# Redistribution of the threshold-compare tiles among the Vector, GpSimd and Scalar engines

A Trainium2 kernel in raw Bass, reviewed for correctness before it was run.

## The reference

~~~python
import numpy as np
import jax
import jax.numpy as jnp
def _softmax(x, axis=-1):
    return jax.nn.softmax(x, axis=axis)
def _gelu(x):
    return jax.nn.gelu(x, approximate=True)
def _silu(x):
    return jax.nn.silu(x)
def _sigmoid(x):
    return jax.nn.sigmoid(x)
def _layernorm(x, axis=-1, eps=1e-05):
    m = jnp.mean(x, axis=axis, keepdims=True)
    v = jnp.var(x, axis=axis, keepdims=True)
    return (x - m) / jnp.sqrt(v + eps)
def _scatter_add(tgt, idx, src, axis=0):
    return tgt.at[idx].add(src)
def _segment_sum(src, seg, n):
    return jax.ops.segment_sum(src, seg, n)
kernel_name = 'mk_adj_resnorm_d1_adj_r2_20b569'
def setup_inputs(seed: int=0):
    np.random.seed(seed)
    _w = jnp.asarray
    def _rec_inputs():
        import jax
        import jax.numpy as jnp
        _gk = jax.random.key(seed)
        x = 0.0002141 + 1 * jax.random.normal(jax.random.fold_in(_gk, 1), (8192, 128), jnp.float32)
        _a = jax.random.bernoulli(jax.random.fold_in(_gk, 2), 0.000976562, (8192, 8192))
        _a = jnp.logical_or(_a, jnp.swapaxes(_a, -1, -2))
        _a = jnp.logical_or(_a, jnp.eye(8192, dtype=bool))
        adj = _a.astype(jnp.int32)
        return (x, adj)
    x, adj = _rec_inputs()
    def _L0_gnn_setup():
        import jax, jax.numpy as jnp
        import numpy as np
        N, IN_DIM, OUT_DIM, K = (3072, 128, 32, 4)
        NEG_SLOPE = 0.2
        key = jax.random.key(seed)
        k1, k2, k3, k4 = jax.random.split(key, 4)
        h = jax.random.normal(k1, (N, IN_DIM), dtype=jnp.float32)
        adj = jax.random.randint(k2, (N, N), 0, 2, dtype=jnp.int32)
        W = jax.random.normal(k3, (OUT_DIM * K, IN_DIM), dtype=jnp.float32) * (1.414 / np.sqrt(IN_DIM))
        a = jax.random.normal(k4, (K, 2 * OUT_DIM), dtype=jnp.float32) * (1.414 / np.sqrt(OUT_DIM))
        return {'h': h, 'adj': adj, 'W': W, 'a': a}
    _L0_gnn_all = _L0_gnn_setup()
    _L0_gnn_in = {k: v for k, v in _L0_gnn_all.items() if k in ('W', 'a')}
    del _L0_gnn_all
    return {'x': x, 'adj': adj, 'L0_gnn_W': _L0_gnn_in['W'], 'L0_gnn_a': _L0_gnn_in['a']}
def reference(x, adj, L0_gnn_W, L0_gnn_a):
    import jax
    import jax.numpy as jnp
    def _L0_gnn_ref(h, adj, W, a):
        import jax, jax.numpy as jnp
        import numpy as np
        N, IN_DIM, OUT_DIM, K = (3072, 128, 32, 4)
        NEG_SLOPE = 0.2
        n = h.shape[0]
        Wh = (h @ W.T).reshape(n, K, OUT_DIM).transpose(1, 0, 2)
        a1 = a[:, :OUT_DIM]
        a2 = a[:, OUT_DIM:]
        score_src = jnp.einsum('knd,kd->kn', Wh, a1)[:, :, None]
        score_dst = jnp.einsum('knd,kd->kn', Wh, a2)[:, None, :]
        e = jax.nn.leaky_relu(score_src + score_dst, NEG_SLOPE)
        e = jnp.where((adj == 0)[None, :, :], -jnp.inf, e)
        alpha = jax.nn.softmax(e, axis=-1)
        alpha = jnp.nan_to_num(alpha, nan=0.0)
        h_prime = jnp.einsum('kij,kjd->kid', alpha, Wh)
        return h_prime.transpose(1, 0, 2).reshape(n, K * OUT_DIM)
    x = _layernorm(x + _L0_gnn_ref(x, adj, L0_gnn_W, L0_gnn_a), axis=-1)
    return x
_drawn_inputs = setup_inputs
def setup_inputs(seed=0):
    import zlib
    import numpy as np
    out = dict(_drawn_inputs(seed))
    spreads = {}
    factors = {}
    for name, (base, spread) in spreads.items():
        noise = np.random.default_rng([zlib.crc32(name.encode()), seed]).standard_normal(out[name].shape)
        drawn = base * np.exp(spread * noise) if base else spread * noise
        out[name] = jnp.asarray(drawn.astype(out[name].dtype))
    for name, factor in factors.items():
        out[name] = (out[name] * factor).astype(out[name].dtype)
    return out
~~~

## The kernel before

This version passed the check below.

~~~python
from contextlib import ExitStack
import concourse.bass as bass
from concourse import mybir
def gat_layernorm(nc, x, adj, W, a, out):
    fp32, bf16, fp16, i32 = mybir.dt.float32, mybir.dt.bfloat16, mybir.dt.float16, mybir.dt.int32
    u8, i8, fp8 = mybir.dt.uint8, mybir.dt.int8, mybir.dt.float8e4
    ALU = mybir.AluOpType
    ACT = mybir.ActivationFunctionType
    AX = mybir.AxisListType
    P = 128
    N, D_IN = x.shape
    HEADS, D_OUT = a.shape[0], a.shape[1] // 2
    D_ALL = HEADS * D_OUT
    SLOPE, EPS = 0.2, 1e-5
    STEEP = 2.0 ** 40
    EXPONENT_BITS = 0x7F800000
    TINY = 1e-37
    ONES = 0x01010101
    U, E = 2, 2
    IB = U * E
    ROWS = IB * P
    GROUPS = N // ROWS
    QUADS = N // ROWS
    JB = N // P
    TJ = 4
    NW = 4
    XT = N // ROWS
    NA = 4
    N8 = 2
    NS = 4
    NL = 2
    WORDS = ROWS * IB // 4
    HC = D_OUT + 1
    BP, FP = 3, 2
    BC, FC = BP * HC, FP * HC
    CH = BC + FC
    CHUNKS = IB * HEADS
    PER_BANK = 512 // CH
    BANKS = -(-CHUNKS // PER_BANK)
    USED = PER_BANK * CH
    PC = D_ALL + 2 * HEADS
    DVE_TILES = [(n, 3) for n in range(IB)] + [(3, 2), (3, 1)]
    POOL_TILES = []
    ACT_TILES = [(n, h) for n in range(IB) for h in range(HEADS) if (n, h) not in DVE_TILES + POOL_TILES]
    ctx = ExitStack()
    with ctx:
        def sb(name, shape, dt):
            return ctx.enter_context(nc.sbuf_tensor(name, shape, dt))
        def sem(name):
            return ctx.enter_context(nc.semaphore(name))
        G_words = sb("G", [P, JB, HEADS * BC], bf16)
        G = G_words[:, :, :].rearrange("p j (h s c) -> p j h s c", h=HEADS, s=BP)
        F = sb("F", [P, JB, HEADS, FP, HC], fp16)
        s_all = sb("s_all", [P, 2, HEADS, ROWS], fp32)
        adj_t = sb("adj_t", [P, NA, IB, ROWS], i32)
        edge = sb("edge", [P, N8, IB, ROWS], i8)
        step = sb("step", [P, NS, HEADS, WORDS], i32)
        rest = sb("rest", [P, NL, HEADS, WORDS], i32)
        xr = sb("xr", [P, 2, IB, D_IN], fp32)
        res, y = xr[:, 0], xr[:, 1]
        edge16 = edge[:, :, :, :].bitcast(bf16)
        step_u8, step_f8, rest_f8 = (
            t[:, :, :, :].bitcast(dt).rearrange("p n h (u i e) -> p n h u i e", u=U, e=E)
            for t, dt in ((step, u8), (step, fp8), (rest, fp8)))
        S_words = step[:, :, :, :].rearrange("p n h w -> p (n h w)").bitcast(fp32)
        w_sb, identf, proj = S_words[:, 0:D_IN], S_words[:, D_IN:D_IN + P], S_words[:, D_IN + P:D_IN + P + PC]
        a_blk = sb("a_blk", [P, 2 * HEADS], fp32)
        identb = sb("identb", [P, P], bf16)
        zeros = sb("zeros", [P, 2], bf16)
        s_row = S_words[0:HEADS, D_IN + P + PC:D_IN + P + PC + 2 * ROWS].rearrange("p (n r) -> p n r", n=2)
        sd = sb("sd", [P, JB, 2 * HEADS], fp32)
        d_steep, d_neg = sd[:, :, 0:HEADS], sd[:, :, HEADS:2 * HEADS]
        Bv, Fv = (s_all[:, 1, h, 0:JB * HEADS].rearrange("p (j h) -> p j h", h=HEADS) for h in range(2))
        alpha = sb("alpha", [P, JB, HEADS], fp32)
        beta = sb("beta", [P, JB, HEADS], fp32)
        d_part = sb("d_part", [P, HEADS], fp32)
        d_max = sb("d_max", [P, HEADS], fp32)
        wh_part = sb("wh_part", [P, 2 * XT], fp32)
        wh_big = sb("wh_big", [P, 2], fp32)
        sigma = sb("sigma", [P, 2], fp32)
        late = sb("late", [P, CHUNKS * CH], fp32)
        WIDE = TJ * HEADS * 2 * HC
        in_S = D_IN + P + PC + 2 * ROWS
        wide = [part.rearrange("p (t h k c) -> p t h k c", t=TJ, h=HEADS, k=2)
                for start, words in ((0, late), (in_S, S_words))
                for part in (words[:, start + n * WIDE:start + (n + 1) * WIDE] for n in range(NW // 2))]
        xT = late[:, 0:2 * ROWS].rearrange("p (n r) -> p n r", n=2)
        acc_sb = late[:, :].rearrange("p (k c) -> p k c", c=CH)
        rden = sb("rden", [P, IB, HEADS], fp32)
        stats = sb("stats", [P, IB, 6], fp32)
        mv = sb("mv", [P, IB, 2], fp32)
        rstd = sb("rstd", [P, IB], fp32)
        eps_t = sb("eps_t", [P, 1], fp32)
        half_t = sb("half_t", [P, IB], fp32)
        Wh = G_words[:, :, :].bitcast(fp32)[:, :, 0:D_ALL]
        bank = [ctx.enter_context(nc.psum_tensor(f"bank{n}", [P, 512], fp32)) for n in range(8)]
        acc, tr, sp = bank[0:BANKS], bank[BANKS:8], bank[BANKS - 2:BANKS]
        edgeT16 = [t[:, :].bitcast(bf16).rearrange("p (u i) -> p u i", u=U) for t in tr]
        edgeT = [t[:, :].bitcast(i32).unsqueeze(1).to_broadcast([P, HEADS, WORDS]) for t in tr]
        sT = nc.dram_tensor("sT_scratch", [HEADS, N], fp32, kind="Internal").ap()
        x_v = x.rearrange("(t u p e) f -> t p u e f", u=U, p=P, e=E)
        o_v = out.rearrange("(t u p e) f -> t p u e f", u=U, p=P, e=E)
        adj_v = adj.rearrange("(g u p e) (q n) -> g q p u e n", u=U, p=P, e=E, n=ROWS)
        sT_v = sT.rearrange("h (t n) -> t h n", n=ROWS)
        def blocks(t):
            return t.rearrange("p (u e) f -> p u e f", u=U)
        consts_set = sem("consts_set")
        w_loaded = sem("w_loaded")
        x_loaded = [sem(f"x_loaded{n}") for n in range(2)]
        xT_psum = sem("xT_psum")
        xT_copied = sem("xT_copied")
        wT_psum = sem("wT_psum")
        proj_set = sem("proj_set")
        wh_psum = sem("wh_psum")
        wh_copied = sem("wh_copied")
        s_copied = sem("s_copied")
        s_stored = sem("s_stored")
        s_loaded = [sem(f"s_loaded{n}") for n in range(2)]
        d_part_set = sem("d_part_set")
        d_max_set = sem("d_max_set")
        args_set = sem("args_set")
        exps_set = sem("exps_set")
        wide_set = sem("wide_set")
        part_set = sem("part_set")
        f_set = sem("f_set")
        rest1_set = sem("rest1_set")
        rest2_set = sem("rest2_set")
        adj_loaded = [sem(f"adj_loaded{n}") for n in range(NA)]
        edge_set = sem("edge_set")
        transposed = sem("transposed")
        act_compared = sem("act_compared")
        dve_compared = sem("dve_compared")
        pool_compared = sem("pool_compared")
        step_set = sem("step_set")
        step_taken = sem("step_taken")
        rest_set = sem("rest_set")
        rest_done = sem("rest_done")
        acc_done = sem("acc_done")
        acc_dve = sem("acc_dve")
        acc_act = sem("acc_act")
        res_loaded = sem("res_loaded")
        var_set = sem("var_set")
        rstd_set = sem("rstd_set")
        y_set = sem("y_set")
        stored = sem("stored")
        dve_chain = sem("dve_chain")
        def chunks_of(b):
            return min(PER_BANK, CHUNKS - b * PER_BANK)
        def quad_no(g, q):
            return g * QUADS + q
        def at(eng, n):
            return n if isinstance(n, int) else eng.snap(n)
        block = ctx.enter_context(nc.Block())
        LEAD = 4
        def done(n):
            return n + LEAD
        @block.sync
        def _(sync):
            sync.sem_inc(stored, 16 * LEAD)
            sync.sem_inc(s_stored, 16 * LEAD)
            sync.dma_start(w_sb, W[:, :]).then_inc(w_loaded, 16)
            sync.wait_ge(consts_set, 1)
            for h in range(HEADS):
                for side in range(2):
                    sync.dma_start(a_blk[h * D_OUT:(h + 1) * D_OUT, side * HEADS + h:side * HEADS + h + 1],
                                   a[h:h + 1, side * D_OUT:(side + 1) * D_OUT].rearrange("o n -> n o")
                                   ).then_inc(w_loaded, 16)
            def x_tile(t, n, waits):
                if waits:
                    sync.wait_ge(xT_psum, t - 1)
                sync.dma_start(blocks(xr[:, n]), x_v[t]).then_inc(x_loaded[n], 16)
            def s_store(t, n):
                sync.wait_ge(s_copied, done(t + 1))
                sync.dma_start(sT_v[t], s_row[:, n]).then_inc(s_stored, 16)
            x_tile(0, 0, False)
            x_tile(1, 1, False)
            with sync.Fori(0, XT // 2 - 1) as u:
                t = 2 * u
                for n in range(2):
                    x_tile(t + n + 2, n, True)
                    s_store(t + n, n)
            for n in range(2):
                s_store(XT - 2 + n, n)
            sync.wait_ge(s_stored, 16 * done(XT))
            def load_s(g, n):
                src = sT_v[g].unsqueeze(0).to_broadcast([P, HEADS, ROWS])
                sync.dma_start(s_all[:, n], src).then_inc(s_loaded[n], 16)
            def load_adj(g, q):
                sync.wait_ge(edge_set, done(at(sync, quad_no(g, q) - NA + 1)))
                for u in range(U):
                    sync.dma_start(adj_t[:, q % NA, u * E:(u + 1) * E], adj_v[g, q, :, u]).then_inc(adj_loaded[q % NA], 16)
            CLOSED = 13
            def group(g, n, first=False, last=False):
                for q in range(QUADS):
                    load_adj(g, q)
                    if q == CLOSED:
                        if first:
                            sync.wait_ge(part_set, done(3 * (JB // TJ)))
                        else:
                            sync.wait_ge(y_set, done(g))
                            sync.dma_start(o_v[g - 1], blocks(y)).then_inc(stored, 16)
                        if not last:
                            load_s(g + 1, 1 - n)
                        sync.dma_start(blocks(res), x_v[g]).then_inc(res_loaded, 16)
            load_s(0, 0)
            group(0, 0, first=True)
            with sync.Fori(0, GROUPS // 2 - 1) as u:
                g = 2 * u + 1
                group(g, 1)
                group(g + 1, 0)
            group(GROUPS - 1, 1, last=True)
            sync.wait_ge(y_set, done(GROUPS))
            sync.dma_start(o_v[GROUPS - 1], blocks(y)).then_inc(stored, 16)
            sync.wait_ge(stored, 16 * done(GROUPS))
        @block.gpsimd
        def _(pool):
            pool.sem_inc(edge_set, LEAD)
            nc.gpsimd.memset(a_blk[:, :], 0.0)
            nc.gpsimd.memset(zeros[:, :], 0.0)
            nc.gpsimd.memset(eps_t[:, :], EPS)
            nc.gpsimd.memset(half_t[:, :], -0.5)
            nc.gpsimd.memset(identb[:, :], 0.0)
            nc.gpsimd.memset(identf, 0.0).then_inc(consts_set, 1)
            pool.wait_ge(consts_set, 1)
            nc.gpsimd.affine_select(out=identb[:, :], in_=identb[:, :], compare_op=ALU.not_equal, fill=1.0,
                                    base=0, pattern=[[-1, P]], channel_multiplier=1).then_inc(consts_set, 1)
            nc.gpsimd.affine_select(out=identf, in_=identf, compare_op=ALU.not_equal, fill=1.0,
                                    base=0, pattern=[[-1, P]], channel_multiplier=1).then_inc(consts_set, 1)
            pool.wait_ge(d_part_set, 1)
            nc.gpsimd.partition_all_reduce(d_max[:, :], d_part[:, :], P, bass.bass_isa.ReduceOp.max).then_inc(d_max_set, 1)
            pool.wait_ge(d_part_set, 2)
            nc.gpsimd.partition_all_reduce(wh_big[:, 1:2], wh_big[:, 0:1], P, bass.bass_isa.ReduceOp.max).then_inc(d_max_set, 1)
            with pool.Fori(0, JB // TJ // NW) as u:
                m = NW * u
                for n in range(NW):
                    pool.wait_ge(part_set, done(3 * m + NW + n + 1))
                    nc.gpsimd.tensor_tensor(wide[n][:, :, :, 0], wide[n][:, :, :, 0], G[:, bass.ds((m + n) * TJ, TJ), :, 1, :],
                                            ALU.subtract).then_inc(rest2_set, 1)
            def take_edges(k):
                pool.wait_ge(adj_loaded[k % NA], 16 * U * (k // NA + 1))
                if k >= N8:
                    pool.wait_ge(transposed, k - N8 + 1)
                nc.gpsimd.tensor_scalar(edge[:, k % N8], adj_t[:, k % NA], 1.0, -1.0, ALU.min, ALU.max).then_inc(edge_set, 1)
            def inverse_deviation(g):
                pool.wait_ge(var_set, g + 1)
                nc.gpsimd.tensor_tensor(rstd[:, :], mv[:, :, 1], half_t[:, :], ALU.pow).then_inc(rstd_set, 1)
            for k in range(N8):
                take_edges(k)
            for g in range(GROUPS):
                if POOL_TILES:
                    pool.wait_ge(s_loaded[g % 2], 16 * (g // 2 + 1))
                for q in range(QUADS):
                    k = quad_no(g, q)
                    if POOL_TILES:
                        if k >= NS:
                            pool.wait_ge(rest_done, k - NS + 1)
                        for n, h in POOL_TILES:
                            last = nc.gpsimd.tensor_scalar(step_u8[:, k % NS, h, n // E, :, n % E], s_all[:, g % 2, h],
                                                           d_neg[:, q * IB + n, h:h + 1], None, ALU.is_ge)
                        last.then_inc(pool_compared, 1)
                    if k + N8 < GROUPS * QUADS:
                        if DVE_TILES:
                            pool.wait_ge(dve_compared, k + 1)
                        take_edges(k + N8)
                    if q == 9 and g > 0:
                        inverse_deviation(g - 1)
            inverse_deviation(GROUPS - 1)
        @block.scalar
        def _(act):
            for ready in (part_set, xT_copied, s_copied, acc_act):
                act.sem_inc(ready, LEAD)
            act.wait_ge(wT_psum, 1)
            nc.scalar.copy(proj, sp[0][:, 0:PC]).then_inc(proj_set, 1)
            with act.Fori(0, XT // 2) as u:
                t = 2 * u
                for n in range(2):
                    act.wait_ge(xT_psum, t + n + 1)
                    if n == 0:
                        act.wait_ge(wh_psum, done(t))
                    nc.scalar.copy(xT[:, n], tr[n][:, :]).then_inc(xT_copied, 1)
                for n in range(2):
                    act.wait_ge(wh_psum, done(t + n + 1))
                    act.wait_ge(s_stored, 16 * done(t))
                    nc.scalar.copy(s_row[:, n], sp[n][0:HEADS, :]).then_inc(s_copied, 1)
            act.wait_ge(args_set, 1)
            nc.scalar.activation(Bv[:, :, :], Bv[:, :, :], ACT.Exp)
            nc.scalar.activation(Fv[:, :, :], Fv[:, :, :], ACT.Exp, scale=SLOPE)
            nc.scalar.activation(alpha[:, :, :], alpha[:, :, :], ACT.Exp)
            nc.scalar.activation(beta[:, :, :], beta[:, :, :], ACT.Exp).then_inc(exps_set, 1)
            with act.Fori(0, JB // TJ // NW) as u:
                m = NW * u
                for part, ready in ((0, wide_set), (1, rest1_set), (2, rest2_set)):
                    for n in range(NW):
                        act.wait_ge(ready, m + n + 1)
                        blk = bass.ds((m + n) * TJ, TJ)
                        last = nc.scalar.copy(G[:, blk, :, part, :], wide[n][:, :, :, 0])
                        if part == 0:
                            last = nc.scalar.activation(F[:, blk, :, 0, :], wide[n][:, :, :, 1], ACT.Copy,
                                                        scale=sigma[:, 0:1])
                        last.then_inc(part_set, 1)
            act.wait_ge(part_set, done(3 * (JB // TJ)))
            act.wait_ge(f_set, JB // TJ)
            def take_sums(g):
                act.wait_ge(acc_done, g + 1)
                act.wait_ge(y_set, done(g))
                for b in range(BANKS // 2, BANKS):
                    n_ch = chunks_of(b)
                    nc.scalar.copy(late[:, b * USED:b * USED + n_ch * CH], acc[b][:, 0:n_ch * CH]).then_inc(acc_act, 1)
            def group(g, n, first=False):
                act.wait_ge(s_loaded[n], 8 * (g + 2 - n))
                for q in range(QUADS):
                    if not first or q >= NS:
                        act.wait_ge(rest_done, at(act, quad_no(g, q) - NS + 1))
                    for b, h in ACT_TILES:
                        last = nc.scalar.activation(step_u8[:, q % NS, h, b // E, :, b % E], s_all[:, n, h], ACT.Sigmoid,
                                                    scale=STEEP, bias=d_steep[:, q * IB + b, h:h + 1])
                    last.then_inc(act_compared, 1)
                    if q == 1 and not first:
                        take_sums(g - 1)
            group(0, 0, first=True)
            with act.Fori(0, GROUPS // 2 - 1) as u:
                g = 2 * u + 1
                group(g, 1)
                group(g + 1, 0)
            group(GROUPS - 1, 1)
            take_sums(GROUPS - 1)
        @block.vector
        def _(dve):
            links = [0]
            def link(ins):
                links[0] += 1
                ins.then_inc(dve_chain, 1)
                return links[0]
            for ready in (wh_copied, acc_dve, y_set):
                dve.sem_inc(ready, LEAD)
            with dve.Fori(0, XT // 2) as u:
                t = 2 * u
                for n in range(2):
                    dve.wait_ge(wh_psum, done(t + n + 1))
                    for half in range(2):
                        src = acc[2 * n + half][:, 0:2 * PC].rearrange("p (b c) -> p b c", b=2)
                        blk = bass.ds((t + n) * IB + 2 * half, 2)
                        nc.vector.tensor_copy(Wh[:, blk, :], src[:, :, 0:D_ALL])
                        nc.vector.tensor_reduce(wh_part[:, bass.ds(2 * (t + n) + half, 1)], src[:, :, 0:D_ALL], AX.XY,
                                                ALU.max, apply_absolute_value=True)
                        nc.vector.tensor_copy(sd[:, blk, :], src[:, :, D_ALL:PC]).then_inc(wh_copied, 1)
            dve.wait_ge(wh_copied, done(2 * XT))
            s_c, d_c = sd[:, :, 0:HEADS], sd[:, :, HEADS:2 * HEADS]
            nc.vector.tensor_reduce(d_part[:, :], d_c.rearrange("p j h -> p h j"), AX.X, ALU.max).then_inc(d_part_set, 1)
            dve.wait_ge(dve_chain, link(nc.vector.tensor_reduce(wh_big[:, 0:1], wh_part[:, :], AX.X, ALU.max)))
            nc.vector.tensor_scalar(wh_big[:, 0:1], wh_big[:, 0:1], 1.0, None, ALU.max).then_inc(d_part_set, 1)
            dve.wait_ge(d_max_set, 1)
            D_b = d_max[:, :].unsqueeze(1).to_broadcast([P, JB, HEADS])
            nc.vector.tensor_tensor(Bv[:, :, :], d_c, D_b, ALU.subtract)
            nc.vector.tensor_tensor(Fv[:, :, :], d_c, D_b, ALU.subtract)
            dve.wait_ge(dve_chain, link(nc.vector.tensor_tensor(alpha[:, :, :], s_c, D_b, ALU.add)))
            dve.wait_ge(dve_chain, link(nc.vector.scalar_tensor_tensor(
                beta[:, :, :], alpha[:, :, :], SLOPE, alpha[:, :, :], ALU.mult, ALU.max)))
            zs = late[:, 0:JB * HEADS].rearrange("p (j h) -> p j h", h=HEADS)
            dve.wait_ge(dve_chain, link(nc.vector.tensor_tensor(zs, alpha[:, :, :], beta[:, :, :], ALU.subtract)))
            dve.wait_ge(dve_chain, link(nc.vector.scalar_tensor_tensor(
                beta[:, :, :], alpha[:, :, :], SLOPE, beta[:, :, :], ALU.mult, ALU.subtract)))
            dve.wait_ge(dve_chain, link(nc.vector.tensor_scalar(d_steep, d_neg, STEEP, None, ALU.mult)))
            nc.vector.tensor_scalar(d_neg, d_neg, -1.0, None, ALU.mult)
            nc.vector.tensor_copy(alpha[:, :, :], zs).then_inc(args_set, 1)
            dve.wait_ge(d_max_set, 2)
            dve.wait_ge(dve_chain, link(nc.vector.tensor_scalar(
                sigma[:, 0:1].bitcast(i32), wh_big[:, 1:2].bitcast(i32), EXPONENT_BITS, None, ALU.bitwise_and)))
            dve.wait_ge(dve_chain, link(nc.vector.tensor_scalar(sigma[:, 1:2], sigma[:, 0:1], 2.0 ** -14, None, ALU.mult)))
            dve.wait_ge(dve_chain, link(nc.vector.reciprocal(sigma[:, 0:1], sigma[:, 1:2])))
            dve.wait_ge(exps_set, 1)
            nc.vector.tensor_scalar(beta[:, :, :], beta[:, :, :], sigma[:, 1:2], None, ALU.mult)
            def weigh(m, n):
                blk = bass.ds((m + n) * TJ, TJ)
                wh = Wh[:, blk, :].rearrange("p j (h c) -> p j h c", h=HEADS)
                for k, v in enumerate((Bv, Fv)):
                    vb = v[:, blk, :]
                    nc.vector.tensor_copy(wide[n][:, :, :, k, D_OUT], vb)
                    last = nc.vector.tensor_tensor(wide[n][:, :, :, k, 0:D_OUT], wh,
                                                   vb.unsqueeze(3).to_broadcast([P, TJ, HEADS, D_OUT]), ALU.mult)
                last.then_inc(wide_set, 1)
            dve.wait_ge(args_set, 1)
            with dve.Fori(0, JB // TJ // NW) as u:
                m = NW * u
                for n in range(NW):
                    dve.wait_ge(part_set, done(3 * m - NW + n + 1))
                    weigh(m, n)
                for n in range(NW):
                    dve.wait_ge(part_set, done(3 * m + n + 1))
                    blk = bass.ds((m + n) * TJ, TJ)
                    for t in range(TJ):
                        last = nc.vector.scalar_tensor_tensor(
                            F[:, (m + n) * TJ + t, :, 1, :], wide[n][:, t, :, 1], sigma[:, 0:1],
                            F[:, (m + n) * TJ + t, :, 0, :], ALU.mult, ALU.subtract)
                    last.then_inc(f_set, 1)
                    nc.vector.tensor_tensor(wide[n][:, :, :, 0], wide[n][:, :, :, 0], G[:, blk, :, 0, :],
                                            ALU.subtract).then_inc(rest1_set, 1)
            dve.wait_ge(part_set, done(3 * (JB // TJ)))
            dve.wait_ge(f_set, JB // TJ)
            def compare(g, q, n, waits=True):
                if DVE_TILES:
                    if q == 0:
                        dve.wait_ge(s_loaded[n], 8 * (g + 2 - n))
                    if waits:
                        dve.wait_ge(rest_done, at(dve, quad_no(g, q) - NS + 1))
                    for b, h in DVE_TILES:
                        last = nc.vector.tensor_scalar(step_u8[:, q % NS, h, b // E, :, b % E], s_all[:, n, h],
                                                       d_neg[:, q * IB + b, h:h + 1], None, ALU.is_ge)
                    last.then_inc(dve_compared, 1)
            def take_step(g, q):
                nth = at(dve, quad_no(g, q) + 1)
                dve.wait_ge(transposed, nth)
                dve.wait_ge(act_compared, nth)
                if POOL_TILES:
                    dve.wait_ge(pool_compared, nth)
                if DVE_TILES:
                    dve.wait_ge(dve_compared, nth)
                nc.vector.tensor_tensor(step[:, q % NS], step[:, q % NS], edgeT[q % 2],
                                        ALU.bitwise_and).then_inc(step_set, 1)
            def take_rest(g, q, waits=True):
                nth = at(dve, quad_no(g, q) + 1)
                dve.wait_ge(step_set, nth)
                if waits:
                    dve.wait_ge(rest_done, at(dve, quad_no(g, q) - NL + 1))
                nc.vector.scalar_tensor_tensor(rest[:, q % NL], step[:, q % NS], ONES, edgeT[q % 2],
                                               ALU.bitwise_xor, ALU.bitwise_and).then_inc(rest_set, 1)
            CHAIN0, CHAIN_STEP = links[0], 10
            def finish(g):
                got = [0]
                def then(ins):
                    got[0] += 1
                    ins.then_inc(dve_chain, 1)
                def wait_last():
                    dve.wait_ge(dve_chain, CHAIN0 + g * CHAIN_STEP + got[0])
                rows = bass.ds(g * IB, IB)
                def per_row(v, width):
                    return v.rearrange("p b h -> p (b h)").unsqueeze(2).to_broadcast([P, CHUNKS, width])
                top, low = acc_sb[:, :, 0:HC], acc_sb[:, :, BC:BC + HC]
                dve.wait_ge(acc_act, done((g + 1) * (BANKS - BANKS // 2)))
                dve.wait_ge(acc_dve, done((g + 1) * (BANKS // 2)))
                nc.vector.tensor_tensor(low, low, acc_sb[:, :, BC + HC:CH], ALU.add)
                then(nc.vector.tensor_tensor(top, top, acc_sb[:, :, HC:2 * HC], ALU.add))
                yield
                wait_last()
                then(nc.vector.tensor_tensor(top, top, acc_sb[:, :, 2 * HC:BC], ALU.add))
                yield
                wait_last()
                nc.vector.tensor_tensor(low, low, per_row(beta[:, rows, :], HC), ALU.mult)
                then(nc.vector.tensor_tensor(top, top, per_row(alpha[:, rows, :], HC), ALU.mult))
                yield
                wait_last()
                then(nc.vector.tensor_tensor(top, top, low, ALU.add))
                yield
                wait_last()
                then(nc.vector.tensor_scalar(rden[:, :, :], top[:, :, D_OUT].rearrange("p (b h) -> p b h", h=HEADS),
                                             TINY, None, ALU.max))
                yield
                wait_last()
                then(nc.vector.reciprocal(rden[:, :, :], rden[:, :, :]))
                yield
                wait_last()
                dve.wait_ge(stored, 16 * done(g))
                then(nc.vector.tensor_tensor(y.rearrange("p b (h c) -> p (b h) c", h=HEADS), top[:, :, 0:D_OUT],
                                             per_row(rden[:, :, :], D_OUT), ALU.mult))
                yield
                wait_last()
                dve.wait_ge(res_loaded, 16 * g + 16)
                then(nc.vector.tensor_tensor(y, y, res, ALU.add))
                yield
                wait_last()
                for b in range(IB):
                    last = nc.vector.bn_stats(stats[:, b], y[:, b])
                then(last)
                wait_last()
                yield
                for b in range(IB):
                    last = nc.vector.bn_aggr(mv[:, b], stats[:, b])
                then(last)
                yield
                wait_last()
                assert got[0] == CHAIN_STEP
                nc.vector.tensor_scalar(mv[:, :, 1], mv[:, :, 1], EPS, None, ALU.add).then_inc(var_set, 1)
                for _ in range(4):
                    yield
                dve.wait_ge(rstd_set, g + 1)
                for b in range(IB):
                    last = nc.vector.tensor_scalar(y[:, b], y[:, b], mv[:, b, 0:1], rstd[:, b:b + 1],
                                                   ALU.subtract, ALU.mult)
                last.then_inc(y_set, 1)
            def take_sums(g):
                dve.wait_ge(acc_done, g + 1)
                for b in range(BANKS // 2):
                    nc.vector.tensor_copy(late[:, b * USED:(b + 1) * USED], acc[b][:, 0:USED]).then_inc(acc_dve, 1)
            def group(g, n, first=False, last=False):
                closing = iter(()) if first else finish(g - 1)
                for q in range(QUADS):
                    take_step(g, q)
                    if q + 1 < QUADS:
                        compare(g, q + 1, n, waits=not first or q + 1 >= NS)
                    elif not last:
                        compare(g + 1, 0, 1 - n)
                    if q == 0 and not first:
                        take_sums(g - 1)
                    elif q > 0:
                        next(closing, None)
                    take_rest(g, q, waits=not first or q >= NL)
                    if q > 0:
                        next(closing, None)
                for _ in closing:
                    pass
            compare(0, 0, 0, waits=False)
            group(0, 0, first=True)
            with dve.Fori(0, GROUPS // 2 - 1) as u:
                g = 2 * u + 1
                group(g, 1)
                group(g + 1, 0)
            group(GROUPS - 1, 1, last=True)
            take_sums(GROUPS - 1)
            for _ in finish(GROUPS - 1):
                pass
        @block.tensor
        def _(pe):
            pe.sem_inc(wh_psum, LEAD)
            pe.wait_ge(consts_set, 3)
            pe.wait_ge(w_loaded, 16 * (1 + 2 * HEADS))
            nc.tensor.transpose(sp[0][:, 0:P], w_sb, identf)
            nc.tensor.matmul(sp[0][:, P:PC], w_sb, a_blk[:, :], start=True, stop=True).then_inc(wT_psum, 1)
            pe.wait_ge(proj_set, 1)
            with pe.Fori(0, XT // 2) as u:
                t = 2 * u
                for n in range(2):
                    pe.wait_ge(x_loaded[n], 8 * t + 16)
                    pe.wait_ge(xT_copied, done(t))
                    for b in range(IB):
                        last = nc.tensor.transpose(tr[n][:, b * P:(b + 1) * P], xr[:, n, b], identf)
                    last.then_inc(xT_psum, 1)
                for n in range(2):
                    pe.wait_ge(xT_copied, done(t + n + 1))
                    if n == 0:
                        pe.wait_ge(wh_copied, done(2 * t))
                        pe.wait_ge(s_copied, done(t))
                    for b in range(IB):
                        nc.tensor.matmul(acc[2 * n + b // 2][:, (b % 2) * PC:(b % 2 + 1) * PC],
                                         xT[:, n, b * P:(b + 1) * P], proj, start=True, stop=True)
                    nc.tensor.matmul(sp[n][0:HEADS, :], proj[:, D_ALL:D_ALL + HEADS], xT[:, n],
                                     start=True, stop=True).then_inc(wh_psum, 1)
            def transpose_edges(q):
                for u in range(U):
                    for b in range(IB):
                        last = nc.tensor.transpose(edgeT16[q % 2][:, u, b * P:(b + 1) * P],
                                                   edge16[:, q % N8, b, u * P:(u + 1) * P], identb[:, :])
                last.then_inc(transposed, 1)
            def add_quad(q, matrix, values, width, first):
                for n in range(IB):
                    for h in range(HEADS):
                        for b in range(IB):
                            c = b * HEADS + h
                            col = c % PER_BANK * CH + first
                            last = nc.tensor.matmul(acc[c // PER_BANK][:, col:col + width],
                                                    matrix[:, h, n // E, b * P:(b + 1) * P, n % E],
                                                    values[:, q * IB + n, h].rearrange("p s c -> p (s c)"),
                                                    start=False, stop=False, skip_group_check=True)
                return last
            def open_sums(g):
                pe.wait_ge(acc_dve, done(g * (BANKS // 2)))
                pe.wait_ge(acc_act, done(g * (BANKS - BANKS // 2)))
                for b in range(BANKS):
                    nc.tensor.matmul(acc[b][:, USED:USED + 2], identb[:, :], zeros[:, :], start=True, stop=False,
                                     skip_group_check=True)
            def close_sums():
                for b in range(BANKS):
                    last = nc.tensor.matmul(acc[b][:, USED:USED + 2], identb[:, :], zeros[:, :], start=False, stop=True,
                                            skip_group_check=True)
                last.then_inc(acc_done, 1)
            def group(g, last=False):
                open_sums(g)
                for q in range(QUADS):
                    k = quad_no(g, q)
                    pe.wait_ge(step_set, at(pe, k + 1))
                    pe.sem_inc(step_taken, 1)
                    add_quad(q, step_f8[:, q % NS], G, BC, 0)
                    pe.wait_ge(rest_set, at(pe, k + 1))
                    if q + 2 < QUADS or not last:
                        pe.wait_ge(edge_set, done(at(pe, k + 3)))
                        transpose_edges(q + 2)
                    else:
                        pe.sem_inc(step_taken, 1)
                    add_quad(q, rest_f8[:, q % NL], F, FC, BC).then_inc(rest_done, 1)
                close_sums()
            pe.wait_ge(s_copied, done(XT))
            for k in range(2):
                pe.wait_ge(edge_set, done(k + 1))
                transpose_edges(k)
            pe.wait_ge(part_set, done(3 * (JB // TJ)))
            pe.wait_ge(f_set, JB // TJ)
            with pe.Fori(0, GROUPS - 1) as g:
                group(g)
            group(GROUPS - 1, last=True)
_INS = ["x", "adj", "L0_gnn_W", "L0_gnn_a"]
def kernel(**inputs):
    import numpy as np
    import concourse.bacc as bacc
    from concourse.bass_utils import run_bass_kernel_spmd
    nc = bacc.Bacc("TRN2", target_bir_lowering=False, num_devices=1)
    arrays, args = {}, []
    for name in _INS:
        v = np.ascontiguousarray(inputs[name])
        arrays[f"in_{name}"] = v
        args.append(nc.dram_tensor(f"in_{name}", v.shape, mybir.dt.from_np(v.dtype), kind="ExternalInput").ap())
    shape = inputs["x"].shape
    args.append(nc.dram_tensor("out", shape, mybir.dt.float32, kind="ExternalOutput").ap())
    gat_layernorm(nc, *args)
    r = run_bass_kernel_spmd(nc, [arrays], core_ids=[0])
    return r.results[0]["out"]
~~~

## The change

Each quad fills 16 step tiles, one per (row block, head), by comparing source scores against a per-partition negated destination score. The change takes tiles (3, 2) and (3, 1) from the Vector engine, which also does the masking, residual and layernorm work, and gives them to GpSimd through the existing `POOL_TILES` path. GpSimd signals `pool_compared`, and the Vector engine waits on it before masking. The Scalar engine keeps its ten tiles and the arithmetic stays the same.

~~~diff
--- before.py
+++ after.py
@@ -38,10 +38,10 @@
     PER_BANK = 512 // CH
     BANKS = -(-CHUNKS // PER_BANK)
     USED = PER_BANK * CH
     PC = D_ALL + 2 * HEADS
-    DVE_TILES = [(n, 3) for n in range(IB)] + [(3, 2), (3, 1)]
-    POOL_TILES = []
+    DVE_TILES = [(n, 3) for n in range(IB)]
+    POOL_TILES = [(3, 2), (3, 1)]
     ACT_TILES = [(n, h) for n in range(IB) for h in range(HEADS) if (n, h) not in DVE_TILES + POOL_TILES]
     ctx = ExitStack()
     with ctx:
         def sb(name, shape, dt):
~~~

## The check

The check is the build for the chip, then a run in the instruction-level simulator with its race detector on. The run must end, and the outputs must be finite and agree with the reference within bounds. The ways it can end:

A. it passes
B. a data race: two accesses to the same memory (SBUF, PSUM or DRAM) that nothing orders, a PSUM bank conflict among them
C. a semaphore race: a wait that different increments can meet, or an increment or clear that is not ordered with a wait and can change what the wait sees
D. deadlock or hang: instructions wait on each other for ever, whether the build finds the cycle, the simulator stops, or the run times out
E. NaN or inf turns up in an output or on the way
F. wrong values: finite, but they differ from the reference by more than the check allows
G. a read of memory that was never written or still holds another tile's data, or an access out of bounds
H. the build refuses the kernel: no space, an operand or instruction that the hardware rules do not allow, or a check of the builder such as low-precision accumulation
I. the chip stops the program with an error

## The review, before the run

**Partition of the tiles.** `DVE_TILES` has 4 tiles, `POOL_TILES` 2 and `ACT_TILES` 10, which makes 16 with no overlap. The Scalar share is unchanged. Odd and even bytes of one word were already written by different engines before the change.

**Steady-state slot reuse: safe.** For k >= 4 GpSimd waits `rest_done >= k - NS + 1`. By then PE has finished both matmul sets of quad k-4, and `rest_set` places the Vector read of that slot earlier still. Before masking, `take_step` waits `pool_compared >= nth`, and there is exactly one increment per quad.

**`s_all`: safe.** GpSimd waits `s_loaded[g % 2] >= 16 * (g // 2 + 1)`. Reloading the other half waits `y_set`, which follows `acc_done` for the group that used it, and therefore follows its `pool_compared`. No two loads on one semaphore overlap.

**`d_neg`: safe.** GpSimd's `part_set` waits follow Vector work issued after `d_neg` was negated.

**Deadlock: none found.**
- At q=8 the Vector engine may wait for `rstd_set`.
- GpSimd reaches `inverse_deviation` at the end of q=9. It first needs quad 5 in `rest_done`, `dve_compared` for quad 9 (issued during q=8, before that wait) and the transposes of quad 9 (issued by PE in quad 7).
- `var_set` was raised at q=6, so no cycle closes.

**Operands and numerics.** fp32 input, a [P, 1] fp32 scalar, `is_ge` and uint8 output are the same operation moved to another engine. No PSUM operand is involved.

**First use of `step`: the doubtful place.** `step` is aliased by `S_words`, which holds setup data and half of the `wide` buffers.
- `in_S` = 128 + 128 + 136 + 1024 = 1416 and `WIDE` = 4·4·2·33 = 1056.
- `wide[2]` therefore occupies words 1416–2471, and `wide[3]` occupies 2472–3527.
- Scalar, Vector and PE all execute a wait for `part_set >= done(3 * (JB // TJ))`, that is done(48), before touching the main loop. GpSimd has no such wait.

GpSimd's last setup wait is `part_set >= done(3 * m + NW + n + 1)` with m=12, n=3, which is done(44). `part_set` counts 45 to 48 are the Scalar copies `nc.scalar.copy(G[:, blk, :, part, :], wide[n][:, :, :, 0])` for part 2. They start after GpSimd's `rest2_set`, and nothing reports their completion back to GpSimd.

After the subtractions GpSimd runs two `take_edges` calls, whose waits are only on `adj_loaded`. It then waits for `s_loaded[0] >= 16`. `load_s(0, 0)` is issued right after `s_stored`, long before the wide loop ends, so it orders nothing here. For k=0 the `rest_done` wait is skipped.

The tile (3, 2) write at k=0 goes to slot 0, h=2, u=1, e=1, which is the odd bytes of words 1024+256 = 1280 to 1535. Copy number 47 reads `wide[2][:, :, :, 0]`, whose first runs are words 1416–1448 and 1482–1514. The bytes overlap on all partitions, and nothing orders the GpSimd write after the Scalar read.

Tile (3, 1) at k=0 covers words 768–1023, which is only old `s_row`; `s_stored` before `load_s` orders that. From k=1 on GpSimd has passed `pool.wait_ge(dve_compared, k + 1)`. That count is raised by a Vector compare after the done(48) wait, so `wide[3]` is covered. With `POOL_TILES` empty GpSimd never wrote `step`, so the missing wait did not matter before.

In time, the two `take_edges` calls (2048 elements each) probably let the 528-element copies finish first. Values would then come out right. A detector that works from ordering should still report the pair. A `part_set >= done(3 * (JB // TJ))` wait on GpSimd before its first compare would close it.

Least trusted place: GpSimd's first compare at k=0 against the last part-2 Scalar copy out of `wide[2]`.

Chances: A 14%, B 77%, C 2%, D 2%, E 0.5%, F 1.5%, G 0.5%, H 2%, I 0.5%.

Forecast: B.

## The result

The version failed with a data race.

~~~text
RaceCondition: Single-core race (core 0)
WRITE(step) without proper synchronization with prior op READ(step) which is Activation instruction #100, but this WRITE is only synchronized with Activation instructions through #97.
Prior Instruction I-2789 : ACT TensorCopy out=[dt.bfloat16@G_set:R[Activation_tmp_2794][[25344, 128], [99, 16], [1, 33]]] in=[dt.float32@step_set+1416:[[8192, 128], [66, 16], [1, 33]]]  update:S[part_set]++1
Current Instruction I-785 :  PL TensorScalarPtr wait:S[s_loaded0]>=16 out=[dt.uint8@step_set+5121:[[32768, 128], [2, 512]]] in=[dt.float32@s_all_set+1024:[[4096, 128], [1, 512]], dt.float32@sd_set+30:[[512, 128], [1, 1]]] op0=AluOpType.is_ge reverse0=False op1=AluOpType.bypass reverse1=False apply_transpose=False is_tensor_scalar_addr=False is_scalar_tensor_tensor=False is_tensor_tensor_scan=False negate_second_output=False 
~~~

## The repair

A later version passed the same check. Against the failing version:

~~~diff
--- before.py
+++ after.py
@@ -246,6 +246,9 @@
                 nc.gpsimd.tensor_tensor(rstd[:, :], mv[:, :, 1], half_t[:, :], ALU.pow).then_inc(rstd_set, 1)
             for k in range(N8):
                 take_edges(k)
+            if POOL_TILES:
+                pool.wait_ge(part_set, done(3 * (JB // TJ)))
+                pool.wait_ge(f_set, JB // TJ)
             for g in range(GROUPS):
                 if POOL_TILES:
                     pool.wait_ge(s_loaded[g % 2], 16 * (g // 2 + 1))
~~~

## Why

**The fault.** The change fills `POOL_TILES = [(3, 2), (3, 1)]`, so GpSimd writes step tiles into `step` for the first time; in setup it had written that memory through `identf` and, in place, through `wide[2]` and `wide[3]`. `step` is not fresh memory: `S_words` is a view of it, and setup puts half of the `wide` buffers there. The other three compute engines end setup with `wait_ge(part_set, done(3 * (JB // TJ)))`. GpSimd has no such line.

**The two accesses.** `in_S` is 128 + 128 + 136 + 1024 = 1416 and `WIDE` is 1056, so `wide[2]` starts at word 1416. This is the `step_set+1416` in the prior instruction, 16 runs of 33 words at a stride of 66.

The current instruction writes uint8 from byte 5121. Tile (3, 2) at slot 0 gives h = 2, u = 1, e = 1, and 2·2048 + 1024 + 1 = 5121. The input offsets agree: `s_all_set+1024` is half 0, head 2, and `sd_set+30` is row block 3, 3·8 + 4 + 2. With `s_loaded0>=16` this is quad 0 of group 0.

The 512 odd bytes lie in words 1280–1535. They meet the first two runs of the read, 1416–1448 and 1482–1514.

**Why nothing orders them.** In the last trip of the GpSimd setup loop m = 12. With n = 3, `part_set, done(3 * m + NW + n + 1)` is done(44). The Scalar work, counted from 1, is:
- one `proj` copy;
- 32 copies in 8 trips;
- 4 exponentials;
- 4 trips of 16 instructions, the last being 86–101.

In that last trip part 0 takes 86–93, part 1 takes 94–97 and part 2 takes 98–101. Forty-four `part_set` increments end at 97, which is the "only synchronized ... through #97". Number 100 is the part-2 copy out of `wide[2]`.

That copy starts after `rest2_set`, which GpSimd raises, but no wait on GpSimd covers its end. `take_edges` at k = 0 and 1 waits only on `adj_loaded`. `s_loaded[0]` follows `s_stored`, which does not depend on this loop's results. The `rest_done` wait is skipped for k < 4.

**The repair.** `pool.wait_ge(part_set, done(3 * (JB // TJ)))` asks for done(48), which the last part-2 copy raises. It stands before the first compare and after every `rest2_set` increment, so it waits for nothing that depends on it. It creates the missing order and is a cure.

`pool.wait_ge(f_set, JB // TJ)` looks redundant for this message. The Vector reads for F come before the `rest1_set` increments. The Scalar part-1 copies wait on those, and GpSimd already waited for the last of those copies. Neither line was run alone. The `if POOL_TILES:` guard only keeps the empty case as it was.

**Not settled.** The message names one pair. Whether the overlap ever happens in time, and whether values would change, is not run.

## On a chip

It could do harm: the architecture page of the Trainium skill says that the engines run in parallel and are ordered only by semaphores, and nothing in the code holds GpSimd's write behind the Scalar read. If the write came first, the third bf16 part of `G` for the first tile of that block, heads 0 and 1, would be read from altered bytes. The two `take_edges` calls in between make this unlikely in time; that rests on the code alone, and neither timing nor effect was run.

## The review in hindsight

The review forecast B and named the pair that the tool reported. The deciding step was to treat `step` as setup memory for the engine that newly writes tiles into it, and to ask each engine for its last wait: "Scalar, Vector and PE all execute a wait for `part_set >= done(3 * (JB // TJ))`". It then put a number on GpSimd's own last wait, done(44) against 48, and closed the ways round through `adj_loaded`, `s_loaded` and the skipped `rest_done`.

Its words 1280–1535 and 1416–1448 match the offsets in the message, and its repair is the first wait of the actual one.

There are small gaps. The sentence that GpSimd never wrote `step` before is too broad: in setup GpSimd fills `identf` and subtracts in place in `wide[2]` and `wide[3]`, all views of `step`; what it never wrote there was a step tile. The review also closed the old `s_row` bytes only for tile (3, 1). Tile (3, 2) also covers words 1280–1415, which on partitions 0–3 were the end of `s_row`. The same chain, `s_stored` and then `load_s`, orders those too. Its remark that the copies would probably finish first remains not run.

## What to carry to other kernels

When work that writes a buffer moves to another engine, list everything that buffer was used for earlier, aliases and setup views included, and check that the new engine has its own wait for the end of each use. Compare the last value that it waits for with the last value that the semaphore reaches: 44 against 48 was the whole fault here. An engine that signals work to another has not thereby learnt that the other has finished. Look hardest at the first trips, where slot-reuse waits are skipped.
